# A change to a kernel

A Trainium2 kernel in raw Bass. Each change is traced through the code before it is run; then its result is given, and at the end why.

## The inputs

The reference program's inputs, by name, type and shape:

~~~text
x: float32 [128, 64, 128]
ctx_1024: float32 [128, 64, 128]
mask_BxS2_bf0: bool [128, 64]
L0_xattn_Wq: float32 [128, 1024]
L0_xattn_Wk: float32 [128, 1024]
L0_xattn_Wv: float32 [128, 1024]
L0_xattn_Wo: float32 [1024, 128]
L0_xattn_bo: float32 [128]
L0_ffn_ln_g: float32 [128]
L0_ffn_ln_b: float32 [128]
L0_ffn_rW: float32 [128, 8]
L0_ffn_rb: float32 [8]
L0_ffn_W1: float32 [8, 128, 256]
L0_ffn_b1: float32 [8, 256]
L0_ffn_W2: float32 [8, 256, 128]
L0_ffn_b2: float32 [8, 128]
~~~

## The kernel

This version passes the check below. Parts that the changes do not touch are left out, as marked.

~~~python
from contextlib import ExitStack
import concourse.bass as bass
from concourse import mybir
F32 = mybir.dt.float32
F32R = mybir.dt.float32r
BF16 = mybir.dt.bfloat16
U8 = mybir.dt.uint8
I32 = mybir.dt.int32
ALU = mybir.AluOpType
ACT = mybir.ActivationFunctionType
AX_X = mybir.AxisListType.X
P = 128
LN_EPS = 1e-5
# ... lines 14 to 16 left out
RING = 4
KEYS = [f"K{h}" for h in range(16)]
PREP = ["ZA", "ZB", "CA", "CB"]
# ... lines 20 to 34 left out
    return len(order) if who is None else sum(unit_owner(name)[who] for name in order)
class Group:
    def __init__(self, order, started, before):
        self.order, self.started, self.before = order, started, before
    def _count(self, who, n):
        if not self.started:
            return total(PREP + self.order[:n], who) if self.order is not PREP else total(self.order[:n], who)
        return total(PREP + ORDER_FIRST, who) + total(ORDER, who) * self.before + total(self.order[:n], who)
    def done(self, name, who=None):
        return self._count(who, self.order.index(name) + 1)
    def freed(self, name):
        n = self.order.index(name) - RING
        before = self.order[n] if n >= 0 else PREP[n]
# ... lines 48 to 50 left out
        return who, self._count(who, 0) - total(PREP[len(PREP) + n + 1:], who)
    def bank(self, name):
        return self.order.index(name) % RING
def xattn_ffn_kernel(nc, x, ctx_in, mask, Wq, Wk, Wv, Wo, bo, ln_g, ln_b, rW, rb, W1, b1, W2, b2, out):
    B, S, D = x.shape
    INNER = Wq.shape[1]
    DH = 64
    H = INNER // DH
    E, _, HF = W1.shape
    FC = HF // P
    NP = B * S // P
    GP = 4
    NG = NP // GP
    TG = GP * P
# ... lines 65 to 68 left out
    assert S == 64 and D == P and H == 16 and E == 8 and FC == 2 and NG == 16 and NT % 4 == 0
# ... lines 70 to 74 left out
    with ExitStack() as es:
        def sb(name, shape, dt=F32):
            return es.enter_context(nc.sbuf_tensor(name, shape, dt))
        def sem(name):
            return es.enter_context(nc.semaphore(name))
        xs = sb("xs", [P, NP, D])
        c_in = sb("c_in", [P, GP, D])
        z = sb("z", [P, GP, D])
        zT = sb("zT", [P, TG])
        cTh = sb("cTh", [P, TG], F32R)
# ... lines 85 to 94 left out
        B1, B2 = FC * D, FC * D + FC
        experts = sb("experts", [P, E, 2 * HF + B2 + D])
        upper_b = sb("upper_b", [P, P], BF16)
        ones_b = sb("ones_b", [P, P], BF16)
        ident = sb("ident", [P, P])
# ... lines 100 to 104 left out
        rb_b = sb("rb_b", [P, E])
        rW_s = sb("rW_s", [P, E])
        vec_rows = sb("vec_rows", [E * FC + 2, P])
        vec_cols = sb("vec_cols", [P, E * FC + 2])
        b1c = vec_cols[:, 0:E * FC]
        gc = vec_cols[:, E * FC:E * FC + 1]
        bc = vec_cols[:, E * FC + 1:E * FC + 2]
        bc_wide = sb("bc_wide", [P, P])
        b1_sum = sb("b1_sum", [P, E * FC])
        rW_g = sb("rW_g", [P, E])
        rb_sum = sb("rb_sum", [P, E])
        rank = sb("rank", [P, E])
        region = sb("region", [P, E])
# ... lines 118 to 121 left out
        norm = [dict(st=sb(f"st{i}", [P, GP, 6]), mv=sb(f"mv{i}", [P, GP, 2]), ve=sb(f"ve{i}", [P, GP]),
                     rs=sb(f"rs{i}", [P, GP]), nm=sb(f"nm{i}", [P, GP])) for i in range(3)]
# ... lines 124 to 129 left out
        next_slot = sb("next_slot", [P, E])
# ... lines 131 to 135 left out
        idle = sb("idle", [P, 1])
        idle_p = sb("idle_p", [P, 1])
        wq_s = kf[:, 0:2, :]
        wk_s = kf[:, 2:4, :]
        wv_s = kf[:, 4:6, :]
        wo_s = kf[:, 6:8, :].rearrange("p a (j n) -> p (a j) n", n=D)
# ... lines 142 to 145 left out
        w1_raw = vf[1][:, :, :, :].rearrange("p a j n -> p (a j n)").rearrange("p (e f) -> p e f", f=HF)
# ... lines 147 to 169 left out
        w_f = [part(B2 + D) for _ in range(DEEP)]
# ... lines 171 to 175 left out
        hid = [p[:, 8 * i:8 * i + 8, :].rearrange("p h s -> p (h s)").rearrange("p (c t) -> p c t", c=FC)
               for p in pr for i in range(2)]
        w_r = [Ah[:, 4 * i:4 * i + 4, :].rearrange("p h d -> p (h d)") for i in range(DEEP)]
        z_hi = [c[:, TILE * i:TILE * (i + 1)] for c in (cTh, cTl) for i in range(2)]
# ... lines 180 to 184 left out
        pad_ix = sb("pad_ix", [P, DEEP, TJ])
        k_tile = sb("k_tile", [P, NB_MAX])
        slots = nc.dram_tensor("slots", [REGION * E + TILE, D + 2], F32, kind="Internal").ap()
        mixed = nc.dram_tensor("mixed", [2 * B * S + DEEP * TILE, D], F32, kind="Internal").ap()
        bank = [es.enter_context(nc.psum_tensor(f"bank{i}", [P, 512], F32)) for i in range(8)]
        ring = bank[0:RING]
# ... lines 191 to 197 stand in the diff
            sem(n) for n in ("mrow_ok", "mk_ps", "mk_ok", "cq_ok", "vec_ps", "vec_ok", "w1_ok"))
        unit = sem("unit")
        act_ev = sem("act_ev")
        dve_ev = sem("dve_ev")
        c_hi = sem("c_hi")
        sc_ps = sem("sc_ps")
# ... lines 204 to 211 left out
        st_ok = sem("st_ok")
        rs_ok = sem("rs_ok")
        z_ok = sem("z_ok")
        bo_ok = sem("bo_ok")
        nl_ok, nx_ok, nz_ok = (sem(n) for n in ("nl_ok", "nx_ok", "nz_ok"))
# ... lines 217 to 226 left out
        fold_ps, fold_ok = sem("fold_ps"), sem("fold_ok")
# ... lines 228 to 239 left out
        block = es.enter_context(nc.Block())
        ROUTE = 23
        def group_of(g, first=False):
            return Group(ORDER_FIRST, False, 0) if first else Group(ORDER, True, g - 1)
        start = Group(PREP, False, 0)
        TAIL_UNIT, TAIL_ACT, TAIL_DVE = (
# ... lines 246 to 255 stand in the diff
            for e in range(E):
                sp.dma_start(experts[:, e, 2 * HF:2 * HF + FC * D].rearrange("p (c n) -> p c n", n=D),
                             W2[e].rearrange("(c p) n -> p c n", p=P)).then_inc(ld_e, 16)
            sp.wait_ge(consts, CONSTS)
            sp.dma_start(slots[E * REGION:E * REGION + TILE, :].rearrange("(j p) c -> p j c", p=P),
                         pad_rows[:, :, :]).then_inc(pad_ok, 16)
            sp.wait_ge(unit, start.done("CB"))
            sp.dma_start(xs[:, GP:2 * GP, :], x_t[:, GP:2 * GP, :]).then_inc(ld_g, 16)
            sp.dma_start(c_in[:, :, :], c_t[:, GP:2 * GP, :]).then_inc(ld_g, 16)
            sp.wait_ge(unit, group_of(0, True).done("CB"))
            sp.dma_start(xs[:, 2 * GP:3 * GP, :], x_t[:, 2 * GP:3 * GP, :]).then_inc(ld_g, 16)
            sp.dma_start(c_in[:, :, :], c_t[:, 2 * GP:3 * GP, :]).then_inc(ld_g, 16)
            with sp.Fori(3, NG) as g:
                sp.wait_ge(unit, group_of(g - 2).done("CB"))
                sp.dma_start(xs[:, bass.ds(g * GP, GP), :], x_t[:, bass.ds(g * GP, GP), :]).then_inc(ld_g, 16)
                sp.dma_start(c_in[:, :, :], c_t[:, bass.ds(g * GP, GP), :]).then_inc(ld_g, 16)
            sp.wait_ge(tab, TAB_NEXT)
            for e in range(E):
                row = sp.value_load(next_i[0:1, e:e + 1], min_val=0, max_val=REGION * E - TILE)
                sp.dma_start(slots[bass.ds(row, TILE), :].rearrange("(j p) c -> p j c", p=P),
                             pad_rows[:, :, :]).then_inc(pad_ok, 16)
            sp.wait_ge(pad_ok, 16 * (E + 1))
            sp.wait_ge(sent, 32 * GP * NG)
            sp.wait_ge(tab, TAB_ALL)
            def load_tile(s, buf):
                row = sp.value_load(tile_row_i[0:1, bass.ds(s, 1)], min_val=0, max_val=REGION * E)
                sp.dma_start(zin[buf], slots[bass.ds(row, TILE), :].rearrange("(j p) c -> p j c", p=P)).then_inc(
# ... lines 283 to 285 left out
            with sp.Fori(1, NT // DEEP) as ss:
                for buf in range(DEEP):
                    s = DEEP * ss + buf
                    sp.wait_ge(ct_ps, s - DEEP + 1)
                    sp.wait_ge(yi_st, 2 * (s - DEEP) + 2)
                    load_tile(s, buf)
            for buf in range(DEEP):
                sp.wait_ge(out_s[buf], 16 * TJ * (NT // DEEP))
            def load_y(g, buf):
                for k in range(2):
                    sp.dma_start(y_in[buf][:, k], mixed[bass.ds(k * NTOK + g * TG, TG), :].rearrange(
# ... lines 297 to 299 left out
            with sp.Fori(0, NG // 4 - 1) as gg:
                for buf in range(4):
                    g = 4 * gg + buf
                    sp.wait_ge(fin, 2 * GP * g + 2 * GP)
                    sp.dma_start(out_t[:, bass.ds(g * GP, GP), :], xs[:, bass.ds(g * GP, GP), :]).then_inc(stored, 16)
                    load_y(g + 4, buf)
            for g in range(NG - 4, NG):
                sp.wait_ge(fin, 2 * GP * g + 2 * GP)
                sp.dma_start(out_t[:, g * GP:g * GP + GP, :], xs[:, g * GP:g * GP + GP, :]).then_inc(stored, 16)
            sp.wait_ge(stored, 16 * NG)
        @block.gpsimd
        def _(pool):
            pool.memset(ident[:, :], 0.0).then_inc(consts, 1)
# ... lines 313 to 320 left out
            for e in range(E):
                pool.memset(rank[:, e:e + 1], float(E - e)).then_inc(consts, 1)
                pool.memset(region[:, e:e + 1], float(REGION * e)).then_inc(consts, 1)
# ... lines 324 to 333 left out
            pool.affine_select(out=ident[:, :], in_=ident[:, :], compare_op=ALU.not_equal, fill=1.0,
# ... lines 335 to 344 left out
            def before_scatter():
                pool.tensor_tensor(idle_p[:, :], half[:, 0:1], half[:, 0:1], ALU.mult).then_inc(idle_ok, 1)
            def prep(g):
                pool.wait_ge(st_ok, 9 * g + 9)
                pool.tensor_tensor(norm[0]["rs"][:, :], norm[0]["ve"][:, :], half[:, :], ALU.pow).then_inc(rs_ok, 1)
                pool.wait_ge(z_ok, GP * g + GP)
                pool.tensor_tensor(xs[:, bass.ds(g * GP, GP), :], xs[:, bass.ds(g * GP, GP), :],
                                   bo_b[:, :].unsqueeze(1).to_broadcast([P, GP, D]), ALU.add).then_inc(bo_ok, 1)
            def x1_deviation(r):
                pool.wait_ge(s1_ok, 9 * r + 9)
                pool.tensor_tensor(norm[1]["rs"][:, :], norm[1]["ve"][:, :], half[:, :], ALU.pow).then_inc(r1_ok, 1)
            def z2_deviation(r):
                pool.wait_ge(s2_ok, 9 * r + 9)
                pool.tensor_tensor(norm[2]["rs"][:, :], norm[2]["ve"][:, :], half[:, :], ALU.pow).then_inc(r2_ok, 1)
                pool.wait_ge(xp_ok, GP * r + GP)
                pool.tensor_tensor(xs[:, bass.ds(r * GP, GP), :], xs[:, bass.ds(r * GP, GP), :], xp[:, :, :],
                                   ALU.add).then_inc(base_ok, 1)
            def next_tokens(r):
                pool.wait_ge(sent, 32 * GP * r)
                pool.tensor_tensor(zrow[:, :, D], zrow[:, :, D], group_step[:, :], ALU.add).then_inc(tok_ok, 1)
# ... lines 365 to 376 left out
            pool.wait_ge(ld_v, 16 * 7)
# ... lines 378 to 419 left out
        def _(act):
            act.dma_start(mask_raw[:, :, :], mask.rearrange("(n two) s -> two n s", two=2)).then_inc(ld_m, 16)
            act.dma_start(vec_rows[0:E * FC, :], b1.rearrange("e (c p) -> (e c) p", p=P)).then_inc(ld_v, 16)
            act.dma_start(vec_rows[E * FC:E * FC + 1, :], ln_g.rearrange("(a d) -> a d", a=1)).then_inc(ld_v, 16)
            act.dma_start(vec_rows[E * FC + 1:E * FC + 2, :], ln_b.rearrange("(a d) -> a d", a=1)).then_inc(ld_v, 16)
            act.dma_start(bo_b[:, :], bo.rearrange("(a d) -> a d", a=1).to_broadcast([P, D])).then_inc(ld_v, 16)
# ... lines 426 to 431 stand in the diff
                               bank[k].rearrange("p (j n) -> p j n", n=P), ACT.Copy).then_inc(pro_tc, 1)
            Ap = Ah[:, :, :].rearrange("p (q two) d -> p two q d", two=2)
            for k in range(8):
                act.wait_ge(pro_m, k + 1)
                src = bank[k].rearrange("p (j n) -> p j n", n=D)
                if k < 4:
                    act.activation(Ap[:, k // 2, 4 * (k % 2):4 * (k % 2) + 4, :], src, ACT.Copy,
                                   scale=DH ** -0.5).then_inc(pro_h, 1)
# ... lines 440 to 458 stand in the diff
                    act.wait_ge(s2_ok, 9 * r)
                apply_norm(lambda t: xp[:, t, :], lambda t: xs[:, r * GP + t, :], norm[1], nx_ok, r, xp_ok)
            def z2_norm(r, rows=zrow, first=False):
                if not first:
                    act.wait_ge(sent, 32 * GP * r)
                apply_norm(lambda t: rows[:, t, 0:D], lambda t: xp[:, t, :], norm[2], nz_ok, r, zn_ok)
            def r_units(done, banks):
                for k in range(2):
                    act.wait_ge(unit, done[k])
                    act.activation(z2T[:, 256 * k:256 * k + 256], ring[banks[k]][:, 0:256],
                                   ACT.Copy).then_inc(act_ev, 1)
# ... lines 470 to 472 left out
            def t_unit(n, par, t):
# ... lines 474 to 476 left out
                act.activation(pT[:, 4 * t:4 * t + 4, :], t_ps.rearrange("p (j n) -> p j n", n=P),
                               ACT.Copy).then_inc(t_ev, 1)
# ... lines 479 to 482 left out
            def group(g, first=False, last=False):
                gr, r = group_of(g, first), g - 1
                for h, name in enumerate(KEYS):
                    if unit_owner(name)[0]:
                        act.wait_ge(unit, gr.done(name))
                        act.activation(kf[:, h, :], ring[gr.bank(name)][:, :], ACT.Copy).then_inc(act_ev, 1)
                    if not first and h in (1, 4):
                        t_unit(GP * g - 1, 1, (h - 1) // 3)
                    if not first and h == 12:
                        x1_norm(r, first=isinstance(g, int) and g == 1)
                for i in range(GP):
                    n, par = GP * g + i, i % 2
                    if not last and i == 3:
                        z_norm(g + 1)
                    for k, name in enumerate(values(i)):
                        act.wait_ge(unit, gr.done(name))
                        if k == 0 and not (first and i < 2):
                            act.wait_ge(att_ps, 2 * n - 2)
                        if first and k == 0 and i < 2:
                            act.wait_ge(w1_ok, 6)
                            act.wait_ge(mk_ps, 8)
                        par_h, q4 = k // 2, k % 2
                        for b in range(2):
                            act.activation(vf[par][64 * par_h:64 * par_h + 64, b, 4 * q4:4 * q4 + 4, :],
                                           ring[gr.bank(name)][64 * b:64 * b + 64, :].rearrange(
                                               "p (j n) -> p j n", n=D), ACT.Copy).then_inc(act_ev, 1)
                        if k == 0:
# ... lines 510 to 512 left out
                            if not first and i == 1:
                                r_units([gr.done("RA"), gr.done("RB")], [gr.bank("RA"), gr.bank("RB")])
                        if k == 1:
                            exp_half(n, par, 1)
                            if not first and i == 0:
                                z2_norm(r, first=isinstance(g, int) and g == 1)
                            if i > 0:
                                t_unit(n - 1, 1 - par, 1)
                    if not first and i == 2:
# ... lines 522 to 528 stand in the diff
            with act.Fori(2, NG - 1) as g:
                group(g)
            group(NG - 1, last=True)
            for t in range(2):
                t_unit(NP - 1, 1, t)
            x1_norm(NG - 1)
            z2_norm(NG - 1, zlast, first=True)
            r_units([TAIL_UNIT + 1, TAIL_UNIT + 2], [0, 1])
            r_exp(NG - 1)
            def hi_part(s, deep):
# ... lines 539 to 541 left out
                act.activation(z_hi[deep], bank[deep % 2][:, 0:TILE], ACT.Copy).then_inc(ch_hi, 1)
            def hidden(s, deep):
# ... lines 544 to 546 left out
                for c in range(FC):
                    act.activation(hid[deep][:, c, :], bank[2 + deep % 2][:, c * TILE:(c + 1) * TILE], ACT.Gelu,
                                   bias=w_f[deep][:, B1 + c:B1 + c + 1]).then_inc(gl_ok, 1)
# ... lines 550 to 558 left out
                    hi_part(DEEP * ss + k, k)
                    hidden(DEEP * ss + k - 1, (k - 1) % DEEP)
            hidden(NT - 1, DEEP - 1)
        @block.tensor
        def _(pe):
            def split_product(ps, lh, ll, rh, rl):
                pe.matmul(ps, lh, rh, start=True, stop=False)
# ... lines 566 to 587 stand in the diff
                for q in range(4):
                    j = 4 * q4 + q
                    lhs = wT[rows, 1, j, :] if k < 4 else wT[rows, 2, j, :]
                    rhs = wT[rows, 0, j, :] if k < 4 else wo_s[rows, j, :]
                    last = pe.matmul(bank[k][:, q * D:(q + 1) * D], lhs, rhs, start=True, stop=True)
                last.then_inc(pro_m, 1)
            pe.wait_ge(mrow_ok, 2)
            for k in range(8):
# ... lines 596 to 602 stand in the diff
            def prep_units(gr, g, names, free=True):
                for name in names:
                    k = PREP.index(name)
                    if free:
                        ring_free(gr, name)
                    if k == 0:
                        pe.wait_ge(z_ok, GP * g + GP)
                    if k == 2:
                        pe.wait_ge(ld_g, 32 * g + 32)
                    for t in range(2):
                        tile = 2 * (k % 2) + t
                        src = z[:, tile, :] if k < 2 else c_in[:, tile, :]
                        last = pe.transpose(ring[gr.bank(name)][:, t * P:(t + 1) * P], src, ident[:, :])
                    last.then_inc(unit, 1)
            def r_transposes(r, k, ps, rows=zrow):
                pe.wait_ge(zn_ok, GP * r + GP)
                for t in range(2):
                    last = pe.transpose(ps[:, t * P:(t + 1) * P], rows[:, 2 * k + t, 0:D], ident[:, :])
                last.then_inc(unit, 1)
            def r_logits(ps):
                for t in range(GP):
                    last = pe.matmul(ps[:, t * E:(t + 1) * E], z2T[:, t * P:(t + 1) * P], rW_g[:, :],
                                     start=True, stop=True)
                last.then_inc(unit, 1)
            def r_ranks(r, ps):
# ... lines 628 to 630 left out
                for t in range(GP - 1):
                    later = GP - 1 - t
                    pe.matmul(ps[:, (t + 1) * E:GP * E].rearrange("p (t e) -> p t e", e=E), ones_b[:, :],
                              chosen_b[:, t, :].unsqueeze(1).to_broadcast([P, later, E]),
# ... lines 635 to 638 left out
                last.then_inc(unit, 1)
            def t_half(n, par, t):
# ... lines 641 to 643 left out
                for q in range(4):
                    j = 4 * t + q
                    last = pe.transpose(t_ps[:, q * P:(q + 1) * P],
                                        pr[par][:, 2 * j:2 * j + 2, :].rearrange("p a s -> p (a s)"), ident[:, :])
# ... lines 648 to 658 left out
            def scores(g, i, hf):
                n = GP * g + i
                if True:
# ... lines 662 to 664 left out
                    mrow = mask_b[:, n, :].unsqueeze(1).to_broadcast([P, 8, S])
                    pe.matmul(heads, ident_b[:, :], mrow, start=True, stop=False, skip_group_check=True)
                    for b in range(2):
                        cols = slice(i * P + 64 * b, i * P + 64 * b + 64)
                        last = pe.matmul(heads[64 * b:64 * b + 64], zT[:, cols], kf[:, 8 * hf:8 * hf + 8, cols],
                                         start=False, stop=True, skip_group_check=True)
                    last.then_inc(sc_ps, 1)
            def value_unit(gr, i, k):
# ... lines 673 to 676 left out
                split_product(ring[gr.bank(name)][:, :].rearrange("p (j n) -> p j n", n=D),
                              cTh[:, toks], cTl[:, toks], Nh[heads], Nl[heads]).then_inc(unit, 1)
            def group(g, first=False, last=False):
                gr, r = group_of(g, first), g - 1
                pe.wait_ge(dve_ev, gr._count(1, 0))
                for h, name in enumerate(KEYS):
                    ring_free(gr, name)
                    split_product(ring[gr.bank(name)][:, :], Ah[:, h, :], Al[:, h, :],
                                  cTh[:, :], cTl[:, :]).then_inc(unit, 1)
                    if not first:
                        if h == 1:
                            t_half(GP * g - 1, 1, 0)
                        if h == 4:
                            attend(GP * g - 1, 1, 0)
                            t_half(GP * g - 1, 1, 1)
                        if h == 7:
# ... lines 693 to 698 stand in the diff
                    scores(g, i, 0)
                    value_unit(gr, i, 0)
                    if i == 0:
                        pe.wait_ge(act_ev, gr.done("K15", 0))
                        pe.wait_ge(dve_ev, gr.done("K15", 1))
                    scores(g, i, 1)
# ... lines 705 to 708 left out
                    if i == 1 and not first:
                        for k, name in enumerate(("RA", "RB")):
                            ring_free(gr, name)
                            r_transposes(r, k, ring[gr.bank(name)])
                    t_half(n - 1, 1 - par, 0)
                    value_unit(gr, i, 1)
                    pe.wait_ge(act_ev, gr.done(values(i - 1)[3], 0))
                    if i < GP - 1:
                        attend(n - 1, 1 - par, 0)
                        if i == 1 and not first:
                            ring_free(gr, "RL")
                            pe.wait_ge(act_ev, gr.done("RB", 0))
                            r_logits(ring[gr.bank("RL")])
                        if i == 2 and not first:
                            ring_free(gr, "RX")
                            r_ranks(r, ring[gr.bank("RX")])
# ... lines 725 to 728 left out
                    else:
                        t_half(n - 1, 1 - par, 1)
                        value_unit(gr, i, 2)
                        value_unit(gr, i, 3)
                        if not last:
                            prep_units(gr, g + 1, PREP[:2])
                        attend(n - 1, 1 - par, 0)
# ... lines 736 to 742 stand in the diff
                group(g)
            group(NG - 1, last=True)
            for t in range(2):
                t_half(NP - 1, 1, t)
            pe.wait_ge(act_ev, TAIL_ACT)
            attend(NP - 1, 1, 0)
            attend(NP - 1, 1, 1)
            pe.wait_ge(dve_ev, TAIL_DVE)
            for k in range(2):
                r_transposes(NG - 1, k, ring[k], zlast)
            pe.wait_ge(act_ev, TAIL_ACT + 2)
            r_logits(ring[2])
            r_ranks(NG - 1, ring[3])
            def rows_t(s, deep):
# ... lines 757 to 759 left out
                for j in range(TJ):
                    last = pe.transpose(bank[deep % 2][:, j * P:(j + 1) * P], zin[deep][:, j, 0:D], ident[:, :])
                last.then_inc(ct_ps, 1)
            def up(s, deep):
                pe.wait_ge(cl_lo, s + 1)
                pe.wait_ge(wc_ok, 2 * s + 2)
                if not isinstance(s, int) or s >= 2:
                    pe.wait_ge(gl_ok, FC * (s - 1))
                for c in range(FC):
                    last = split_product(bank[2 + deep % 2][:, c * TILE:(c + 1) * TILE],
                                         w_r[deep][:, c * P:(c + 1) * P], w_r[deep][:, HF + c * P:HF + (c + 1) * P],
                                         z_hi[deep], z_lo[deep])
                last.then_inc(up_ps, 1)
            def down(s, deep):
                pe.wait_ge(gl_ok, FC * (s + 1))
                if not isinstance(s, int) or s >= 2:
                    pe.wait_ge(yv_ok, s - 1)
                for j in range(TJ):
                    for c in range(FC):
                        last = pe.matmul(bank[4 + deep % 2][:, j * D:(j + 1) * D],
                                         hid[deep][:, c, j * P:(j + 1) * P], w_f[deep][:, c * D:(c + 1) * D],
                                         start=(c == 0), stop=(c == FC - 1))
# ... lines 782 to 790 left out
                for k in range(DEEP):
                    rows_t(DEEP * ss + k, k)
                    up(DEEP * ss + k - 1, (k - 1) % DEEP)
                    down(DEEP * ss + k - 2, (k - 2) % DEEP)
            up(NT - 1, DEEP - 1)
            down(NT - 2, DEEP - 2)
# ... lines 797 to 802 stand in the diff
                                bank[k].rearrange("p (j n) -> p j n", n=P)).then_inc(pro_tc, 1)
            dve.wait_ge(vec_ps, 1)
# ... lines 805 to 817 stand in the diff
                dve.tensor_copy(experts[:, :, 0:HF].bitcast(F32R), w1_raw).then_inc(w1_ok, 1)
# ... lines 819 to 824 stand in the diff
                                  ALU.mult).then_inc(mrow_ok, 1)
            dve.wait_ge(consts, CONSTS)
            for b in range(2):
                dve.tensor_copy(causal_q[64 * b:64 * b + 64, :],
                                causal[64 * b:64 * b + 64, 64 * b:64 * b + 64]).then_inc(cq_ok, 1)
            Ahp = Ah[:, :, :].rearrange("p (q two) d -> p two q d", two=2)
            Alp = Al[:, :, :].rearrange("p (q two) d -> p two q d", two=2)
            for k in range(8):
                dve.wait_ge(pro_h, k + 1)
                src = bank[k].rearrange("p (j n) -> p j n", n=D)
                js = slice(4 * (k % 2), 4 * (k % 2) + 4)
                if k < 4:
                    dve.scalar_tensor_tensor(out=Alp[:, k // 2, js, :], in0=src, scalar=DH ** -0.5,
                                             in1=Ahp[:, k // 2, js, :].bitcast(F32), op0=ALU.mult,
                                             op1=ALU.subtract).then_inc(pro_l, 1)
# ... lines 840 to 866 stand in the diff
                    dve.tensor_tensor(cTl[:, 256 * k:256 * k + 256], ring[gr.bank(name)][:, 0:256],
                                      cTh[:, 256 * k:256 * k + 256].bitcast(F32), ALU.subtract).then_inc(dve_ev, 1)
            def add_attention(n):
                dve.wait_ge(att_ps, 2 * n + 2)
                dve.tensor_tensor(xs[:, n, :], o_ps[:, 0:D], xs[:, n, :], ALU.add).then_inc(att_ok, 1)
            def shift_half(n, par, t):
                hs = slice(8 * t, 8 * t + 8)
                src = s_ps[t][:, :].rearrange("p (h s) -> p h s", s=S)
                dve.wait_ge(sc_ps, 2 * n + t + 1)
                dve.reduce_max(mx[:, par, hs], src, AX_X).then_inc(sm_st, 1)
                dve.wait_ge(sm_st, 6 * n + t + 1)
                dve.tensor_tensor(pr[par][:, hs, :], src, mx[:, par, hs].unsqueeze(2).to_broadcast([P, 8, S]),
                                  ALU.subtract).then_inc(shifted, 1)
            def normalize_half(n, par, t):
# ... lines 881 to 886 left out
                dve.tensor_tensor(pr[par][:, hs, :], pr[par][:, hs, :],
                                  ri[:, par, hs].unsqueeze(2).to_broadcast([P, 8, S]), ALU.mult).then_inc(probs, 1)
            wide_ranks = rank[:, :].unsqueeze(1).to_broadcast([P, GP, E])
            def wide(a):
                return a.unsqueeze(2).to_broadcast([P, GP, E])
# ... lines 892 to 898 left out
            def route_a(r, ps, ready, freed, rows=zrow, first=False):
                ch = Chain(r, 0)
                dve.wait_ge(unit, ready)
                dve.tensor_tensor(rt[:, 2], ps[:, 0:GP * E].rearrange("p (t e) -> p t e", e=E),
                                  rb_sum[:, :].unsqueeze(1).to_broadcast([P, GP, E]), ALU.add).then_inc(dve_ev, 1)
# ... lines 904 to 907 left out
                ch.step(dve.scalar_tensor_tensor(out=rt[:, 3], in0=rt[:, 0], scalar=0.0, in1=wide_ranks,
                                                 op0=ALU.is_equal, op1=ALU.mult))
                if not first:
# ... lines 911 to 913 left out
                ch.step(dve.scalar_tensor_tensor(out=rt[:, 5], in0=rt[:, 4], scalar=-1e30, in1=rt[:, 0],
                                                 op0=ALU.mult, op1=ALU.add))
                ch.step(dve.reduce_max(rq[:, 2], rt[:, 5], AX_X))
                ch.step(dve.tensor_tensor(rt[:, 6], rt[:, 5], wide(rq[:, 2]), ALU.is_equal))
                ch.step(dve.tensor_tensor(rt[:, 6], rt[:, 6], wide_ranks, ALU.mult))
                ch.step(dve.reduce_max(rq[:, 3], rt[:, 6], AX_X))
                ch.step(dve.tensor_tensor(rt[:, 5], wide_ranks, wide(rq[:, 3]), ALU.is_equal))
                dve.tensor_tensor(chosen_b[:, :, :], rt[:, 4], rt[:, 5], ALU.add).then_inc(ch_ok, 1)
                assert ch.at == 10
            def route_b(r):
# ... lines 924 to 927 left out
                ch.step(dve.tensor_tensor(rt[:, 7], rt[:, 1], chosen_b[:, :, :], ALU.mult))
                ch.step(dve.reduce_sum(rq[:, 5], rt[:, 7], AX_X))
                ch.step(dve.scalar_tensor_tensor(out=rq[:, 6], in0=rq[:, 4], scalar=1e-8, in1=rq[:, 5],
                                                 op0=ALU.mult, op1=ALU.max))
                ch.step(dve.reciprocal(rq[:, 7], rq[:, 6]))
                ch.step(dve.tensor_tensor(rt[:, 7], rt[:, 7], wide(rq[:, 7]), ALU.mult))
                for k in range(2):
                    dve.tensor_tensor(rt[:, 8 if k else 6], rt[:, 7], rt[:, 4 + k], ALU.mult).then_inc(rt_ok, 1)
# ... lines 936 to 942 left out
            def route_c(r, ps, ready, ix=slot_ix):
                ch = Chain(r, 10)
                dve.wait_ge(unit, ready)
                ch.step(dve.tensor_tensor(rt[:, 2], ps[:, 0:GP * E].rearrange("p (t e) -> p t e", e=E),
                                          next_slot[:, :].unsqueeze(1).to_broadcast([P, GP, E]), ALU.add))
                dve.tensor_tensor(next_slot[:, :], ps[:, GP * E:GP * E + E], next_slot[:, :],
                                  ALU.add).then_inc(dve_ev, 1)
                for k in range(2):
                    dve.tensor_tensor(rt[:, 8 + k], rt[:, 2], rt[:, 4 + k], ALU.mult).then_inc(rt_ok, 1)
# ... lines 952 to 958 left out
            def group(g, first=False, last=False):
                gr, r = group_of(g, first), g - 1
                if not first:
                    add_attention(GP * g - 2)
                for h, name in enumerate(KEYS):
                    if unit_owner(name)[1]:
                        dve.wait_ge(unit, gr.done(name))
                        dve.tensor_copy(kf[:, h, :], ring[gr.bank(name)][:, :]).then_inc(dve_ev, 1)
                    if not first:
                        if h == 3 and not (isinstance(g, int) and g == 1):
                            route_b(g - 2)
                        if h == 7:
                            add_attention(GP * g - 1)
                            dve.wait_ge(att_ok, GP * g)
                            norm_stats(lambda t: xs[:, r * GP + t, :], norm[1], s1_ok, r)
                        if h == 11:
                            norm_shift(norm[1], r1_ok, r, nx_ok)
                        if h == 15:
                            dve.wait_ge(xp_ok, GP * r + GP)
                            norm_stats(lambda t: xp[:, t, :], norm[2], s2_ok, r)
                for i in range(GP):
                    n, par = GP * g + i, i % 2
                    if not (first and i < 2):
# ... lines 982 to 984 left out
                    if i == 0:
                        dve.wait_ge(bo_ok, g + 1)
                        if not first:
                            norm_shift(norm[2], r2_ok, r, nz_ok)
                    elif i > 1:
                        add_attention(n - 2)
                    if not last and i == 1:
                        prep_stats(g + 1)
                    normalize_half(n, par, 0)
                    normalize_half(n, par, 1)
                    if not last and i == 1:
                        norm_shift(norm[0], rs_ok, g + 1, nl_ok)
                    if i == 1 and not first:
                        route_a(r, ring[gr.bank("RL")], gr.done("RL"), gr.done("RL", 1),
                                first=isinstance(g, int) and g == 1)
                    if i == 2 and not first:
# ... lines 1001 to 1009 stand in the diff
            with dve.Fori(2, NG - 1) as g:
                group(g)
            group(NG - 1, last=True)
            add_attention(NP - 2)
            add_attention(NP - 1)
            dve.wait_ge(att_ok, NP)
            norm_stats(lambda t: xs[:, (NG - 1) * GP + t, :], norm[1], s1_ok, NG - 1)
            norm_shift(norm[1], r1_ok, NG - 1, nx_ok)
            route_b(NG - 2)
            dve.wait_ge(xp_ok, GP * NG)
            norm_stats(lambda t: xp[:, t, :], norm[2], s2_ok, NG - 1)
            norm_shift(norm[2], r2_ok, NG - 1, nz_ok)
            route_a(NG - 1, ring[2], TAIL_UNIT + 3, TAIL_DVE + 1, zlast, first=True)
            route_c(NG - 1, ring[3], TAIL_UNIT + 4, slot_ix_last)
# ... lines 1024 to 1029 left out
            step(dve.tensor_copy(next_i[:, :], next_slot[:, :]))
            assert count[0] == TAB_NEXT
            step(dve.tensor_tensor(n_tok, next_slot[:, :], region[:, :], ALU.subtract))
            step(dve.tensor_tensor(reg_cmp, n_tok.unsqueeze(2).to_broadcast([P, E, NB_MAX]),
                                   k_tile[:, :].unsqueeze(1).to_broadcast([P, E, NB_MAX]), ALU.is_gt))
            step(dve.reduce_sum(n_tile, reg_cmp, AX_X))
            step(dve.tensor_tensor(tri, rank[:, :].unsqueeze(1).to_broadcast([P, E, E]),
                                   rank[:, :].unsqueeze(2).to_broadcast([P, E, E]), ALU.is_ge))
            step(dve.tensor_tensor(tri_n, tri, n_tile.unsqueeze(1).to_broadcast([P, E, E]), ALU.mult))
            step(dve.reduce_sum(tile_end, tri_n, AX_X))
            dve.wait_ge(tn_ok, 1)
            step(dve.tensor_tensor(tile_cmp, tile_no.unsqueeze(2).to_broadcast([P, NT, E]),
                                   tile_end.unsqueeze(1).to_broadcast([P, NT, E]), ALU.is_ge))
            step(dve.reduce_sum(tile_e, tile_cmp, AX_X))
            step(dve.tensor_tensor(tile_cnt, tile_cmp, n_tile.unsqueeze(1).to_broadcast([P, NT, E]), ALU.mult))
            step(dve.reduce_sum(tile_st, tile_cnt, AX_X))
            step(dve.tensor_scalar(tile_live, tile_e, float(E), float(TILE), ALU.is_lt, ALU.mult))
            step(dve.tensor_tensor(tile_st, tile_no, tile_st, ALU.subtract))
            step(dve.tensor_tensor(tile_st, tile_st, tile_live, ALU.mult))
            step(dve.scalar_tensor_tensor(out=tile_row, in0=tile_e, scalar=float(REGION), in1=tile_st,
                                          op0=ALU.mult, op1=ALU.add))
            step(dve.tensor_copy(tile_row_i[:, :], tile_row))
            step(dve.tensor_scalar(tile_code, tile_e, -1.0, float(E), ALU.mult, ALU.add))
# ... lines 1053 to 1056 left out
            def weights(s, deep):
                e = dve.value_load(tile_e_i[0:1, bass.ds(s, 1)], min_val=0, max_val=E - 1)
                src = experts[:, bass.ds(e, 1), :].rearrange("p a c -> p (a c)")
# ... lines 1060 to 1062 left out
                dve.tensor_copy(w_r[deep], src[:, 0:2 * HF]).then_inc(wc_ok, 1)
                dve.tensor_copy(w_f[deep], src[:, 2 * HF:]).then_inc(wc_ok, 1)
# ... lines 1065 to 1070 left out
            def destinations(s, deep):
                dve.wait_ge(zi[deep], 4 * (s - deep) + 16)
                dve.tensor_scalar(ix_f[deep][:, 0, :], zin[deep][:, :, D + 1], tile_code[:, bass.ds(s, 1)],
                                  float(-NTOK), ALU.is_equal, ALU.mult).then_inc(yi_st, 1)
                dve.wait_ge(yi_st, 2 * s + 1)
                dve.scalar_tensor_tensor(out=ix_f[deep][:, 1, :], in0=ix_f[deep][:, 0, :], scalar=float(NTOK),
                                         in1=zin[deep][:, :, D], op0=ALU.add, op1=ALU.add).then_inc(yi_st, 1)
            def results(s, deep):
# ... lines 1079 to 1081 left out
                dve.tensor_tensor(y_sb[deep], bank[4 + deep % 2][:, 0:TJ * D].rearrange("p (j d) -> p j d", d=D),
                                  w_f[deep][:, B2:].unsqueeze(1).to_broadcast([P, TJ, D]), ALU.add).then_inc(yv_ok, 1)
# ... lines 1084 to 1099 left out
            def add_experts(g, buf):
                dve.wait_ge(yl[buf], 8 * (g - buf) + 32)
                for k in range(2):
                    if k == 1:
                        dve.wait_ge(fin, 2 * GP * g + GP)
                    for t in range(GP):
                        dve.scalar_tensor_tensor(
                            out=xs[:, g * GP + t, :], in0=y_in[buf][:, k, t, :],
                            scalar=wgt[:, k, bass.ds(g * GP + t, 1)], in1=xs[:, g * GP + t, :],
                            op0=ALU.mult, op1=ALU.add).then_inc(fin, 1)
# ... lines 1110 to 1116 left out
def kernel(**inputs):
# ... lines 1118 to 1127 left out
    for i, (shape, dtype) in enumerate(_OUTS):
# ... lines 1129 to 1134 left out
~~~

## The check

Each version is built for the chip and then run in the instruction-level simulator with its race detector on. The run must end, and the outputs must be finite and agree with the reference within bounds. A version can fail by a data race, a semaphore race, a deadlock, NaN or inf, wrong values, a read of memory that it has not written, or a refusal by the build. The simulator fills memory that was never written with NaN and refuses most reads of bytes that still belong to an earlier tile. The race detector takes semaphore waits and drains, with what follows from them, as order. Queue order serves between TensorE's matmuls and transposes, except in the row-tile case below; on another engine it does not order a compute instruction's write after an earlier compute instruction's read, whatever the distance. It also counts as data races, when nothing orders them, two engines on one PSUM bank and 32-partition quadrant, reads included; two matmuls from different row tiles of one tiling mode into one bank and quadrant; and two Pool instructions in which different Q7 cores both read or both write the same 16 partitions, the cores being counted from each operand's start partition. A wait on an engine's compute instruction covers its earlier compute instructions. Most reads of SBUF or PSUM bytes last written under another tensor's name are refused, padding included.

## Change 1, to the kernel above

~~~diff
--- before.py
+++ after.py
@@ -191,7 +191,8 @@
         s_ps = bank[4:6]
         t_ps = bank[6]
         o_ps = bank[7]
-        ld_w, ld_c, ld_m, ld_v, ld_e, ld_g = (sem(n) for n in ("ld_w", "ld_c", "ld_m", "ld_v", "ld_e", "ld_g"))
+        ld_w = [sem(f"ld_w{i}") for i in range(4)]
+        ld_m, ld_v, ld_e, ld_g = (sem(n) for n in ("ld_m", "ld_v", "ld_e", "ld_g"))
         consts, pro_t, pro_tc, pro_m, pro_h, pro_l = (
             sem(n) for n in ("consts", "pro_t", "pro_tc", "pro_m", "pro_h", "pro_l"))
         mrow_ok, mk_ps, mk_ok, cq_ok, vec_ps, vec_ok, w1_ok = (
@@ -246,10 +247,10 @@
             total(PREP + ORDER_FIRST, who) + total(ORDER, who) * (NG - 1) - total(PREP, who) for who in (None, 0, 1))
         @block.sync
         def _(sp):
-            sp.dma_start(wq_s, Wq.rearrange("d (a n) -> d a n", a=2)).then_inc(ld_w, 16)
-            sp.dma_start(wk_s, Wk.rearrange("d (a n) -> d a n", a=2)).then_inc(ld_w, 16)
-            sp.dma_start(wv_s, Wv.rearrange("d (a n) -> d a n", a=2)).then_inc(ld_w, 16)
-            sp.dma_start(wo_s, Wo.rearrange("(j p) n -> p j n", p=P)).then_inc(ld_w, 16)
+            sp.dma_start(wq_s, Wq.rearrange("d (a n) -> d a n", a=2)).then_inc(ld_w[0], 16)
+            sp.dma_start(wk_s, Wk.rearrange("d (a n) -> d a n", a=2)).then_inc(ld_w[1], 16)
+            sp.dma_start(wv_s, Wv.rearrange("d (a n) -> d a n", a=2)).then_inc(ld_w[2], 16)
+            sp.dma_start(wo_s, Wo.rearrange("(j p) n -> p j n", p=P)).then_inc(ld_w[3], 16)
             sp.dma_start(xs[:, 0:GP, :], x_t[:, 0:GP, :]).then_inc(ld_g, 16)
             sp.dma_start(c_in[:, :, :], c_t[:, 0:GP, :]).then_inc(ld_g, 16)
             sp.dma_start(w1_raw, W1.rearrange("e d f -> d e f")).then_inc(ld_e, 16)
@@ -426,6 +427,19 @@
             act.dma_start(rb_b[:, :], rb.rearrange("(a d) -> a d", a=1).to_broadcast([P, E])).then_inc(ld_v, 16)
             act.dma_start(rW_s[:, :], rW).then_inc(ld_v, 16)
             act.dma_start(experts[:, :, 2 * HF + B2:], b2.rearrange("(a e) d -> a e d", a=1).to_broadcast([P, E, D])).then_inc(ld_v, 16)
+            def prep_units(gr):
+                for k, name in enumerate(PREP):
+                    act.wait_ge(unit, gr.done(name))
+                    dst = zT if k < 2 else cTh
+                    act.activation(dst[:, 256 * (k % 2):256 * (k % 2) + 256], ring[gr.bank(name)][:, 0:256],
+                                   ACT.Copy).then_inc(act_ev, 1)
+            def apply_norm(dst, src, m, ready, n, done):
+                act.wait_ge(ready, n + 1)
+                for t in range(GP):
+                    act.activation(dst(t), src(t), ACT.Identity, bias=m["nm"][:, t:t + 1],
+                                   scale=m["rs"][:, t:t + 1]).then_inc(done, 1)
+            def z_norm(g):
+                apply_norm(lambda t: z[:, t, :], lambda t: xs[:, g * GP + t, :], norm[0], nl_ok, g, z_ok)
             for k in range(3):
                 act.wait_ge(pro_t, k + 1)
                 act.activation(wT[:, k // 2, 4 * (k % 2):4 * (k % 2) + 4, :],
@@ -440,19 +454,8 @@
                 else:
                     act.activation(Nh[:, (k - 4) // 2, 4 * (k % 2):4 * (k % 2) + 4, :], src,
                                    ACT.Copy).then_inc(pro_h, 1)
-            def prep_units(gr):
-                for k, name in enumerate(PREP):
-                    act.wait_ge(unit, gr.done(name))
-                    dst = zT if k < 2 else cTh
-                    act.activation(dst[:, 256 * (k % 2):256 * (k % 2) + 256], ring[gr.bank(name)][:, 0:256],
-                                   ACT.Copy).then_inc(act_ev, 1)
-            def apply_norm(dst, src, m, ready, n, done):
-                act.wait_ge(ready, n + 1)
-                for t in range(GP):
-                    act.activation(dst(t), src(t), ACT.Identity, bias=m["nm"][:, t:t + 1],
-                                   scale=m["rs"][:, t:t + 1]).then_inc(done, 1)
-            def z_norm(g):
-                apply_norm(lambda t: z[:, t, :], lambda t: xs[:, g * GP + t, :], norm[0], nl_ok, g, z_ok)
+                if k == 4:
+                    z_norm(0)
             def x1_norm(r, first=False):
                 if not first:
                     act.wait_ge(base_ok, r)
@@ -522,7 +525,6 @@
                         r_exp(r)
                 if not last:
                     prep_units(gr)
-            z_norm(0)
             prep_units(start)
             group(0, first=True)
             group(1)
@@ -566,22 +568,16 @@
                 pe.matmul(ps, lh, rl, start=False, stop=False)
                 return pe.matmul(ps, ll, rh, start=False, stop=True)
             pe.wait_ge(consts, CONSTS)
-            pe.wait_ge(ld_w, 64)
             for k in range(6):
                 w = (wq_s, wk_s, wv_s)[k // 2]
+                pe.wait_ge(ld_w[k // 2], 16)
                 for j in range(4):
                     last = pe.transpose(bank[k][:, j * P:(j + 1) * P], w[:, k % 2, j * P:(j + 1) * P], ident[:, :])
                 last.then_inc(pro_t, 1)
             pe.wait_ge(ld_v, 16 * 7)
             pe.transpose(bank[7][:, 0:E * FC + 2], vec_rows[:, :], ident[0:E * FC + 2, 0:E * FC + 2]).then_inc(vec_ps, 1)
             pe.wait_ge(pro_tc, 6)
-            pe.wait_ge(vec_ok, 2)
-            pe.wait_ge(ld_e, 16 * (E + 1))
-            for u in range(E * FC):
-                pe.matmul(bank[6][:, u:u + 1], w1_raw[:, u // FC, (u % FC) * P:(u % FC + 1) * P], bc,
-                          start=True, stop=True)
-            pe.matmul(bank[6][:, 32:32 + E], bc_wide[:, :], rW_s[:, :], start=True, stop=True).then_inc(fold_ps, 1)
-            pe.wait_ge(fold_ok, 1)
+            pe.wait_ge(ld_w[3], 16)
             for k in range(8):
                 hp, q4 = (k // 2) % 2, k % 2
                 rows = slice(64 * hp, 64 * hp + 64)
@@ -596,7 +592,6 @@
                 pe.wait_ge(pro_l, k + 1)
                 pe.matmul(bank[k][:, :].rearrange("p (n s) -> p n s", s=S), sel2[:, :],
                           mask_row[:, 8 * k:8 * k + 8, :], start=True, stop=True).then_inc(mk_ps, 1)
-            pe.wait_ge(mk_ok, 8)
             def ring_free(gr, name):
                 who, value = gr.freed(name)
                 pe.wait_ge(dve_ev if who else act_ev, value)
@@ -693,6 +688,8 @@
                             attend(GP * g - 1, 1, 1)
                 for i in range(GP):
                     n, par = GP * g + i, i % 2
+                    if first and i == 0:
+                        pe.wait_ge(fold_ok, 1)
                     if i == 0:
                         pe.wait_ge(act_ev, gr.done("K7", 0))
                         pe.wait_ge(dve_ev, gr.done("K7", 1))
@@ -736,7 +733,15 @@
                         if not last:
                             prep_units(gr, g + 1, PREP[2:])
                         attend(n - 1, 1 - par, 1)
+            pe.wait_ge(mk_ok, 4)
             prep_units(start, 0, PREP, free=False)
+            pe.wait_ge(mk_ok, 8)
+            pe.wait_ge(vec_ok, 2)
+            pe.wait_ge(ld_e, 16 * (E + 1))
+            for u in range(E * FC):
+                pe.matmul(bank[6][:, u:u + 1], w1_raw[:, u // FC, (u % FC) * P:(u % FC + 1) * P], bc,
+                          start=True, stop=True)
+            pe.matmul(bank[6][:, 32:32 + E], bc_wide[:, :], rW_s[:, :], start=True, stop=True).then_inc(fold_ps, 1)
             group(0, first=True)
             group(1)
             with pe.Fori(2, NG - 1) as g:
@@ -797,6 +802,22 @@
             down(NT - 1, DEEP - 1)
         @block.vector
         def _(dve):
+            def norm_stats(src, m, done, g):
+                for t in range(GP):
+                    dve.bn_stats(m["st"][:, t, :], src(t)).then_inc(done, 1)
+                dve.wait_ge(done, 9 * g + 4)
+                dve.memset(idle[:, :], 0.0)
+                for t in range(GP):
+                    dve.bn_aggr(m["mv"][:, t, :], m["st"][:, t, :]).then_inc(done, 1)
+                dve.wait_ge(done, 9 * g + 8)
+                dve.tensor_scalar(m["ve"][:, :], m["mv"][:, :, 1], LN_EPS, None, ALU.add).then_inc(done, 1)
+            def norm_shift(m, ready, g, done):
+                dve.wait_ge(ready, g + 1)
+                dve.scalar_tensor_tensor(out=m["nm"][:, :], in0=m["mv"][:, :, 0], scalar=-1.0, in1=m["rs"][:, :],
+                                         op0=ALU.mult, op1=ALU.mult).then_inc(done, 1)
+            def prep_stats(g):
+                dve.wait_ge(ld_g, 32 * g + 32)
+                norm_stats(lambda t: xs[:, g * GP + t, :], norm[0], st_ok, g)
             for k in range(3, 6):
                 dve.wait_ge(pro_t, k + 1)
                 dve.tensor_copy(wT[:, k // 2, 4 * (k % 2):4 * (k % 2) + 4, :],
@@ -805,13 +826,6 @@
             dve.tensor_copy(vec_cols[:, :], bank[7][:, 0:E * FC + 2]).then_inc(vec_ok, 1)
             dve.wait_ge(vec_ok, 1)
             dve.tensor_copy(bc_wide[:, :], bc.to_broadcast([P, P])).then_inc(vec_ok, 1)
-            dve.wait_ge(fold_ps, 1)
-            b1_out = experts[:, :, 2 * HF + B1:2 * HF + B2]
-            dve.tensor_tensor(b1_out, bank[6][:, 0:E * FC].rearrange("p (e c) -> p e c", c=FC),
-                              b1c.rearrange("p (e c) -> p e c", c=FC), ALU.add).then_inc(w1_ok, 1)
-            dve.tensor_tensor(rb_sum[:, :], bank[6][:, 32:32 + E], rb_b[:, :], ALU.add).then_inc(fold_ok, 1)
-            dve.tensor_scalar(rW_g[:, :], rW_s[:, :], gc, None, ALU.mult).then_inc(w1_ok, 1)
-            dve.tensor_copy(next_slot[:, :], region[:, :]).then_inc(w1_ok, 1)
             def split_w1():
                 dve.tensor_scalar(w1_raw, w1_raw, gc, None, ALU.mult).then_inc(w1_ok, 1)
                 dve.wait_ge(w1_ok, 4)
@@ -819,6 +833,7 @@
                 dve.wait_ge(w1_ok, 5)
                 dve.tensor_tensor(experts[:, :, HF:2 * HF].bitcast(F32R), w1_raw, experts[:, :, 0:HF],
                                   ALU.subtract).then_inc(w1_ok, 1)
+            prep_stats(0)
             dve.wait_ge(ld_m, 16)
             for k in range(2):
                 dve.tensor_scalar(mask_row[:, 32 * k:32 * k + 32, :], mask_raw[:, 32 * k:32 * k + 32, :], NEG, None,
@@ -840,27 +855,13 @@
                 else:
                     dve.tensor_tensor(Nl[:, (k - 4) // 2, js, :], src, Nh[:, (k - 4) // 2, js, :].bitcast(F32),
                                       ALU.subtract).then_inc(pro_l, 1)
+                if k == 1:
+                    norm_shift(norm[0], rs_ok, 0, nl_ok)
             dve.wait_ge(cq_ok, 2)
             for k in range(8):
                 dve.wait_ge(mk_ps, k + 1)
                 dve.tensor_tensor(mask_b[:, 8 * k:8 * k + 8, :], bank[k].rearrange("p (n s) -> p n s", s=S),
                                   causal_q[:, :].unsqueeze(1).to_broadcast([P, 8, S]), ALU.min).then_inc(mk_ok, 1)
-            def norm_stats(src, m, done, g):
-                for t in range(GP):
-                    dve.bn_stats(m["st"][:, t, :], src(t)).then_inc(done, 1)
-                dve.wait_ge(done, 9 * g + 4)
-                dve.memset(idle[:, :], 0.0)
-                for t in range(GP):
-                    dve.bn_aggr(m["mv"][:, t, :], m["st"][:, t, :]).then_inc(done, 1)
-                dve.wait_ge(done, 9 * g + 8)
-                dve.tensor_scalar(m["ve"][:, :], m["mv"][:, :, 1], LN_EPS, None, ALU.add).then_inc(done, 1)
-            def norm_shift(m, ready, g, done):
-                dve.wait_ge(ready, g + 1)
-                dve.scalar_tensor_tensor(out=m["nm"][:, :], in0=m["mv"][:, :, 0], scalar=-1.0, in1=m["rs"][:, :],
-                                         op0=ALU.mult, op1=ALU.mult).then_inc(done, 1)
-            def prep_stats(g):
-                dve.wait_ge(ld_g, 32 * g + 32)
-                norm_stats(lambda t: xs[:, g * GP + t, :], norm[0], st_ok, g)
             def prep_units(gr):
                 for k, name in enumerate(("CA", "CB")):
                     dve.wait_ge(act_ev, gr.done(name, 0))
@@ -1001,9 +1002,14 @@
                         route_c(r, ring[gr.bank("RX")], gr.done("RX"))
                 if not last:
                     prep_units(gr)
-            prep_stats(0)
-            norm_shift(norm[0], rs_ok, 0, nl_ok)
             prep_units(start)
+            dve.wait_ge(fold_ps, 1)
+            b1_out = experts[:, :, 2 * HF + B1:2 * HF + B2]
+            dve.tensor_tensor(b1_out, bank[6][:, 0:E * FC].rearrange("p (e c) -> p e c", c=FC),
+                              b1c.rearrange("p (e c) -> p e c", c=FC), ALU.add).then_inc(w1_ok, 1)
+            dve.tensor_tensor(rb_sum[:, :], bank[6][:, 32:32 + E], rb_b[:, :], ALU.add).then_inc(fold_ok, 1)
+            dve.tensor_scalar(rW_g[:, :], rW_s[:, :], gc, None, ALU.mult).then_inc(w1_ok, 1)
+            dve.tensor_copy(next_slot[:, :], region[:, :]).then_inc(w1_ok, 1)
             split_w1()
             group(0, first=True)
             group(1)
~~~

### Trace

1. The hunks, in the diff's order.
 - Semaphores: `ld_w` becomes four; `ld_c` goes.
 - SP: the Wq, Wk, Wv and Wo loads each increment their own `ld_w[i]`.
 - ACT: `prep_units`, `apply_norm` and `z_norm` are defined earlier. `z_norm(0)` moves into the `pro_h` loop after k == 4 and leaves its place before `prep_units(start)`.
 - PE prologue: the wait on 64 becomes one wait of 16 per matrix. The fold into bank 6 goes, with its waits on `vec_ok` 2, `ld_e` and `fold_ok`. A wait on `ld_w[3]` comes in.
 - - PE: `mk_ok` 8 leaves its place after the mask loop. `mk_ok` 4 now precedes `prep_units(start)`; after it come `mk_ok` 8 and the fold. `fold_ok` is awaited at i == 0 of the first group.
 - DVE: the norm helpers move up, `prep_stats(0)` precedes the mask work, `norm_shift` 0 follows k == 1 of the `pro_l` loop, and the fold consumers follow `prep_units(start)`.

2. Weight semaphores. Each `ld_w[i]` gets one DMA of 16. PE waits 16 on `ld_w[k // 2]` for k = 0..5, so Wq serves k = 0 and 1, Wk 2 and 3, Wv 4 and 5. Wo is first read as `wo_s[rows, j, :]` for k ≥ 4 in the product loop, after `ld_w[3]`. The Trainium skill's DMA page says only the full 16 means that all data landed, and each wait takes a full 16 on a semaphore of its own. This is sounder than a shared count.

3. ACT and DVE crossing: can `z_norm(0)` inside the `pro_h` loop hang? ACT at k == 4 has posted `pro_h` 5 and waits for `nl_ok` 1. DVE posts that after its k == 1 step, which needs `pro_h` 2, already given, and `rs_ok` 1. Pool's `prep` posts `rs_ok` once `st_ok` reaches 9; `prep_stats(0)` gives 4 + 4 + 1 = 9 before the mask work. Where Pool calls `prep(0)` is left out, so nothing is built on it. In the printed lines no cycle shows. `z` is written with no earlier reader, and `xs` group 0 landed under `ld_g` 32, before `nl_ok`.

4. `mk_ok` 4 before `prep_units(start)`. PREP names use ring banks 0 to 3. DVE reads bank k for mask k, so `mk_ok` 4 covers banks 0..3. PE's later writes to banks 4, 5 and 6 follow `mk_ok` 8. That closes.

5. Fold at its new place. PE waits `mk_ok` 8, `vec_ok` 2 and `ld_e` 16·9 = 144 and writes bank 6. DVE reaches `fold_ps` after `prep_units(start)`, which needs ACT's prep evictions, all fed by PE work before the fold. So no cycle. `w1_raw` is scaled in place by `split_w1` only after `fold_ps`, so PE's reads come first. ACT's first write of `vf[1]`, the bytes of `w1_raw`, waits `w1_ok` 6; the increments are `b1_out` 1, `rW_g` 2, `next_slot` 3, then 4, 5 and 6 in `split_w1`, so the internal waits on 4 and 5 still match.

6. Bank 6 is `t_ps`. Its first use in group 0 is `t_half` at i = 1, after `fold_ok` 1 at i == 0. `fold_ok` hangs on the `rb_sum` instruction, and a wait on it covers the earlier `b1_out` read on the same engine. That closes too.

7. The waits that went with the removed PE block. Old: after `pro_tc` 6 came `vec_ok` 2 and `fold_ok` 1, then the product loop. New: `pro_tc` 6, `ld_w[3]` 16, then the product loop k = 0..7. Which bank readers did each wait cover?
 - Banks 0..5 are read by the copies that post `pro_tc`: ACT for k = 0..2, DVE for 3..5. `pro_tc` 6 covers these.
 - Bank 6 has no earlier reader now.
 - Bank 7 is written by `pe.transpose(bank[7][:, 0:E * FC + 2], vec_rows[:, :], ...)` with `vec_ps`. DVE reads it in `dve.tensor_copy(vec_cols[:, :], bank[7][:, 0:E * FC + 2]).then_inc(vec_ok, 1)`, columns 0..17 on all partitions.

8. Is that DVE read ordered before the product k = 7, which writes `bank[7][:, 0:128]` at q = 0? On DVE the `vec_cols` copy stands after the k = 3..5 copies and after `dve.wait_ge(vec_ps, 1)`. The third DVE `pro_tc` increment therefore belongs to an instruction before the copy, so `pro_tc` 6 can be reached with the copy not yet begun.

9. Can another wait supply the order? `ld_w[3]` is a DMA on SP and depends on nothing at DVE. Inside the product loop the printed lines for k = 0..7 hold four matmuls and `last.then_inc(pro_m, 1)`, with no wait. `mrow_ok` 2, which DVE posts later and which would cover the copy, is awaited only after all eight products. `vec_ok` 2 now stands far below, before the fold. `pe.wait_ge(ld_v, 16 * 7)` precedes the transpose and says nothing of its reader. So PE's write of bank 7 and DVE's read of it have no path between them.

10. Consequence. The transpose, the copy and the k = 7 product touch the same bank and the same quadrants. The 28 matmuls ahead of k = 7 may give DVE time, but time is not order. The Trainium skill's PSUM page says that TensorE writing and VectorE reading one bank and quadrant is not arbitrated and raises a collision, so a semaphore must guard the bank. The detector reports unordered accesses.

11. Remaining places: `bc_wide` and `vec_cols` reach PE behind `vec_ok` 2, still awaited before the fold. `rW_g` and `rb_sum` are first read by the router in later groups, after `fold_ok` or `w1_ok` traffic. No other open place appears.

12. Weighing. The unguarded pair on bank 7 exists on every schedule, since no wait connects them, and it lies early in the prologue, before any wrong value could reach an output. Pool's left-out lines leave a small doubt about a hang but show none. The forecast is a data race on bank 7 between the DVE `vec_cols` copy and the k = 7 product.

Verdict before the run: it fails with a data race (chance of passing: 6 in 100).

### Result

The version failed with a data race.

~~~text
PsumBankConflict: PSUM bank conflict (core 0): PE WRITE(bank7) and the earlier DVE READ(bank7) both use PSUM bank 7, partitions 0-31, and nothing orders them: the earlier instruction is DVE instruction #4 and engine PE is only synchronized with DVE instructions through #3.
Prior Instruction I-3599 : DVE TensorCopy wait:S[vec_ps]>=1 out=[dt.float32@vec_cols_set:[[18, 128], [1, 18]]] in=[dt.float32@bank7_set:[[512, 128], [1, 18]]]  update:S[vec_ok]++1
Current Instruction I-1873 :  PE Matmult out=[dt.float32@bank7_set:[[512, 128], [1, 128]]] in=[dt.float32@kf_set+527872:[[8192, 64], [1, 128]], dt.float32@kf_set+530944:[[8192, 64], [1, 128]]] start_tensor_calc=True stop_tensor_calc=True tile_size=(64, 128) tile_position=(64, 0) 
~~~

## Trying a fix

Steps 7 to 9 found it: I-3599, DVE instruction #4, is the `vec_cols` copy from bank 7; I-1873 is the k = 7 product. PE is synchronized only through #3, the third DVE `pro_tc` copy. The moved `vec_ok` wait must return here, for count 1.

~~~diff
--- before.py
+++ after.py
@@ -579,4 +579,5 @@
             pe.wait_ge(pro_tc, 6)
             pe.wait_ge(ld_w[3], 16)
+            pe.wait_ge(vec_ok, 1)
             for k in range(8):
                 hp, q4 = (k // 2) % 2, k % 2
~~~

`vec_ok` 1 is posted by the bank 7 copy itself, so all products follow that read. The copy needs only the transposes already issued, so no cycle arises. The second increment follows DVE's own wait on 1, so the uncounted increment is safe. The fold still waits for 2. The remaining risk is a hidden fault in the left-out Pool lines before `prep(0)`, or an overlay there; the printed orders close. Chance of passing: 88 in 100.

The patched version passed the check.

The pass confirms the order on bank 7 in the simulator; it was not run on a chip. The patch cures the fault but orders more than needed: products k = 0 to 6 do not write bank 7, yet they too wait for the copy, an overlap given up. "must return here" is false: `pe.wait_ge(vec_ok, 1)` just before the k = 7 matmuls would also order the pair. The rest of the change stays.

## Why change 1 failed

The check's rule decides: two engines that touch one PSUM bank and quadrant need an order, and a wait on an engine's compute instruction covers its earlier compute instructions, not its later ones. In the version before the change, `pe.wait_ge(vec_ok, 2)` and, below it, `pe.wait_ge(fold_ok, 1)` stood ahead of the product loop and protected the bank. The change moved both below the products.

A chip is exposed too: the Trainium skill's PSUM page says such an overlap raises `PSUM_COLLISION`, and that a colliding read mostly returns wrong data. Whether the two would overlap in time was not tried on a chip.

The trace in hindsight. The forecast before the failing run was right. Steps 7 to 9 decided it: they listed the waits removed with the fold block and found no other path. Recounted: 18 columns, 4 × 7 = 28 matmuls before k = 7, `st_ok` 9, `ld_e` 144 and six `w1_ok` increments all hold. Step 3 left Pool's call of `prep(0)` open because the call is not printed; the failing run's message does not settle it, but the patched version keeps `z_norm(0)` and `norm_shift` in their new places and completes. Step 6 leans on left-out lines for the first `t_half`. Step 2's "sounder than a shared count" is wrong: the old wait on 64 took the full total of the four loads, so it was just as sound. The four semaphores only let PE start on one matrix before the others have landed. No second fault was named.

To carry over. When a block with its waits is moved later on one engine, list every reader those waits also covered, and check that each bank rewritten in between still has a wait that reaches that reader, not merely an earlier instruction on its engine.
